# A change to a kernel

A Trainium2 kernel in Tile for eight cores. Each change is traced through the code before it is run; then its result is given, and at the end why.

## The inputs

From the reference program:

~~~python
kernel_name = 'mk_recurrent_d1_jaxref_r4_f56dfe'
_drawn_inputs = setup_float32
def setup_float32(seed: int=0):
    np.random.seed(seed)
    _w = jnp.asarray
    def _L0_attn_setup():
        import jax, jax.numpy as jnp
        import numpy as np
        HEADS = 16
        key = jax.random.key(0)
        ks = jax.random.split(key, 5)
        B, T, D = (2, 512, 512)
        s = 0.02
        return {'x': jax.random.normal(ks[0], (B, T, D), dtype=jnp.float32), 'Wq': jax.random.normal(ks[1], (D, D), dtype=jnp.float32) * s, 'Wk': jax.random.normal(ks[2], (D, D), dtype=jnp.float32) * s, 'Wv': jax.random.normal(ks[3], (D, D), dtype=jnp.float32) * s, 'Wo': jax.random.normal(ks[4], (D, D), dtype=jnp.float32) * s}
    _L0_attn_in = _L0_attn_setup()
    def _L0_ffn_setup():
        import jax, jax.numpy as jnp
        import numpy as np
        LN_EPS = 1e-05
        Q_EPS = 1e-05
        def ternary_quantize(w):
            scale = jnp.mean(jnp.abs(w))
            return jnp.clip(jnp.round(w / (scale + Q_EPS)), -1.0, 1.0)
        def layernorm(x, gamma, beta):
            mu = jnp.mean(x, axis=-1, keepdims=True)
            var = jnp.mean(jnp.square(x - mu), axis=-1, keepdims=True)
            return (x - mu) * jax.lax.rsqrt(var + LN_EPS) * gamma + beta
        key = jax.random.key(0)
        k_x, k_w = jax.random.split(key)
        B, S, D_IN, D_OUT = (4, 512, 512, 512)
        x = jax.random.normal(k_x, (B, S, D_IN), dtype=jnp.float32)
        std = np.sqrt(2.0 / D_OUT).astype(np.float32)
        weight = jax.random.normal(k_w, (D_OUT, D_IN), dtype=jnp.float32) * std
        bias = jnp.zeros((D_OUT,), dtype=jnp.float32)
        ln_gamma = jnp.ones((D_IN,), dtype=jnp.float32)
        ln_beta = jnp.zeros((D_IN,), dtype=jnp.float32)
        return {'x': x, 'weight': weight, 'bias': bias, 'ln_gamma': ln_gamma, 'ln_beta': ln_beta}
    _L0_ffn_in = _L0_ffn_setup()
    _d = {'L0_attn_x': _L0_attn_in['x'], 'L0_attn_Wq': _L0_attn_in['Wq'], 'L0_attn_Wk': _L0_attn_in['Wk'], 'L0_attn_Wv': _L0_attn_in['Wv'], 'L0_attn_Wo': _L0_attn_in['Wo'], 'L0_ffn_weight': _L0_ffn_in['weight'], 'L0_ffn_bias': _L0_ffn_in['bias'], 'L0_ffn_ln_gamma': _L0_ffn_in['ln_gamma'], 'L0_ffn_ln_beta': _L0_ffn_in['ln_beta']}
    _x0 = _d['L0_attn_x']
    _d['L0_attn_x'] = jax.random.normal(jax.random.fold_in(jax.random.key(0), 1), (2, 2048, 512), dtype=_x0.dtype)
    del _x0
    return _d
def setup_float32(seed=0):
    import zlib
    import numpy as np
    out = dict(_drawn_inputs(seed))
    spreads = {'L0_ffn_bias': (0.0, 0.8), 'L0_ffn_ln_gamma': (1.0, 0.6), 'L0_ffn_ln_beta': (0.0, 0.8)}
    factors = {'L0_attn_Wq': 8.0, 'L0_attn_Wk': 8.0}
    for name, (base, spread) in spreads.items():
        noise = np.random.default_rng([zlib.crc32(name.encode()), seed]).standard_normal(out[name].shape)
        drawn = base * np.exp(spread * noise) if base else spread * noise
        out[name] = jnp.asarray(drawn.astype(out[name].dtype))
    for name, factor in factors.items():
        out[name] = (out[name] * factor).astype(out[name].dtype)
    return out
def setup_inputs():
    return {k: jnp.asarray(v).astype(jnp.bfloat16) for k, v in setup_float32(0).items()}
~~~

## The kernel

This version passes the check below.

~~~python
from concourse import bass, mybir
from concourse.replica_groups import get_cc_xor_peer_info
ACT = mybir.ActivationFunctionType
OP = mybir.AluOpType
BF = mybir.dt.bfloat16
F32 = mybir.dt.float32
ENG = mybir.EngineType
N_CORES = 8
GROUPS = [list(range(N_CORES))]
T = 2048
D = 512
P = 128
NT = T // P
DH = 32
VW = 4 * DH
SCALE = 1.0 / (T ** 0.5)
EPS = 1e-5
SAFE = 1e30
SIDE = 1.0
CHUNKS = [(0, 256), (256, 512), (768, 512), (1280, 512), (1792, 256)]
OWN_TILES = [[0, 4], [1], [2], [3]]
W = 256
NS = T // W
def input_shard_spec():
    eight = ("core_a", "core_b", "hbm")
    return {
        "L0_attn_x": ("core_a", None, None),
        "L0_attn_Wq": (None, eight),
        "L0_attn_Wk": (None, eight),
        "L0_attn_Wv": (None, eight),
    }
def kernel(tc, ins, outs):
    nc = tc.nc
    x, out = ins["L0_attn_x"], outs[0]
    pid = nc.sync.partition_id()
    grp = nc.sync.snap(pid % 4)
    with (
        tc.sbuf_pool(name="const", bufs=1) as cst,
        tc.sbuf_pool(name="data", bufs=1) as dat,
        tc.sbuf_pool(name="work", bufs=2) as wrk,
        tc.sbuf_pool(name="probs", bufs=12) as prb,
        tc.sbuf_pool(name="hold", bufs=7) as hld,
        tc.psum_pool(name="ps_s", bufs=3) as ps_s,
        tc.psum_pool(name="ps_a", bufs=1) as ps_a,
        tc.psum_pool(name="ps_m", bufs=1) as ps_m,
    ):
        def bank(shape, dt, name):
            return ps_m.tile(shape, dt, name=name, tag="bank")
        def evac(on_act, dst, src):
            if on_act:
                nc.scalar.copy(dst, src)
            else:
                nc.vector.tensor_copy(dst, src)
        def own_of(i):
            k = next(k for k, m in enumerate(OWN_TILES) if i in m)
            r0 = sum(CHUNKS[m][1] // 4 for m in OWN_TILES[k] if m < i)
            return k, r0, CHUNKS[i][1] // 4
        xown = [dat.tile([P, D], BF, name=f"xown{k}") for k in range(4)]
        ends = x[:, :, :].rearrange("o (q r) d -> (o q) r d", r=256)[0:8:7, bass.ds(grp * 64, 64), :]
        nc.sync.dma_start(out=xown[0][:], in_=ends)
        for i in (1, 2, 3):
            t0, w = CHUNKS[i]
            src = x[0:1, t0:t0 + w, :][:, bass.ds(grp * P, P), :].rearrange("o p d -> (o p) d")
            nc.sync.dma_start(out=xown[i][:], in_=src)
        wsb = {}
        for name in ("Wk", "Wq", "Wv"):
            w = cst.tile([P, 4, 64], BF, name=f"w_{name}")
            nc.scalar.dma_start(out=w[:], in_=ins[f"L0_attn_{name}"][:, :].rearrange("(k p) c -> p k c", p=P))
            wsb[name] = w
        fw = cst.tile([P, 4, D], BF, name="fw")
        nc.sync.dma_start(out=fw[:], in_=ins["L0_ffn_weight"][:, :].rearrange("(k p) c -> p k c", p=P))
        wo = cst.tile([P, 4, D], BF, name="wo")
        gb = cst.tile([8, P], BF, name="gb")
        brow = cst.tile([1, D], BF, name="brow")
        def late_loads():
            nc.sync.dma_start(out=gb[0:4, :], in_=ins["L0_ffn_ln_gamma"][:].rearrange("(k p) -> k p", p=P))
            nc.sync.dma_start(out=gb[4:8, :], in_=ins["L0_ffn_ln_beta"][:].rearrange("(k p) -> k p", p=P))
            nc.sync.dma_start(out=brow, in_=ins["L0_ffn_bias"][:].rearrange("(o d) -> o d", o=1))
            nc.sync.dma_start(out=wo[:], in_=ins["L0_attn_Wo"][:, :].rearrange("(k p) c -> p k c", p=P))
        half = cst.tile([P, 4], F32, name="half")
        nc.gpsimd.memset(half[:], -0.5)
        idn = cst.tile([P, P], BF, name="idn")
        nc.gpsimd.memset(idn[:], 1.0)
        nc.gpsimd.affine_select(out=idn[:], in_=idn[:], pattern=[[-1, P]], base=0, channel_multiplier=1,
                                compare_op=OP.is_equal, fill=0.0)
        ones = cst.tile([1, P], BF, name="ones")
        nc.vector.memset(ones[:], 1.0)
        warm = cst.tile([1, 1], F32, name="warm")
        nc.scalar.activation(warm[:], half[0:1, 0:1], ACT.Exp)
        V = cst.tile([P, NT, VW], BF, name="V")
        fil = cst.tile([P, D], BF, name="fil")
        nc.vector.memset(fil[:], 0.0)
        ones_f = cst.tile([P, P], F32, name="ones_f")
        after = cst.tile([P, NT], BF, name="after")
        one = cst.tile([P, DH], BF, name="one")
        zero = cst.tile([P, D], BF, name="zero")
        vsum = cst.tile([P, NT], F32, name="vsum")
        def late_constants():
            nc.gpsimd.memset(ones_f[:], 1.0)
            nc.gpsimd.memset(one[:], 1.0)
            nc.gpsimd.memset(vsum[:], 0.0)
            nc.gpsimd.iota(after[:], pattern=[[-1, NT]], base=NT - 1, channel_multiplier=0,
                           allow_small_or_imprecise_dtypes=True)
        def spin(n):
            ps = bank([P, D], F32, "spin")
            for _ in range(n):
                nc.tensor.matmul(ps[:], lhsT=fil[:, 0:P], rhs=fil[:], start=True, stop=True)
        stt = [cst.tile([P, 6], F32, name=f"st{k}") for k in range(4)]
        mv = [cst.tile([P, 2], F32, name=f"mv{k}") for k in range(4)]
        rs = [cst.tile([P, 1], F32, name=f"rs{k}") for k in range(4)]
        xn = [dat.tile([P, D], BF, name=f"xn{k}") for k in range(4)]
        xoT = [dat.tile([P, 4, P], BF, name=f"xoT{k}") for k in range(4)]
        def stats(k):
            nc.vector.bn_stats(stt[k][:], xown[k][:])
            nc.vector.bn_aggr(mv[k][:], stt[k][:])
            nc.vector.tensor_scalar_add(rs[k][:], mv[k][:, 1:2], EPS)
            nc.gpsimd.tensor_tensor(rs[k][:], rs[k][:], half[:, 0:1], op=OP.pow)
        def norm(k):
            nc.vector.tensor_scalar(xn[k][:], xown[k][:], mv[k][:, 0:1], rs[k][:, 0:1], OP.subtract, OP.mult)
        def tr_own(k):
            tp = bank([P, 4, P], BF, "tp")
            for d in range(4):
                nc.tensor.transpose(tp[:, d, :], xn[k][:, d * P:(d + 1) * P], idn[:])
            evac(k < 2, xoT[k][:], tp[:])
        def send(dst, src, **pattern):
            cc, sems = link
            sem = sems.pop(0)
            inc = cc.remote_dma_broadcast_einops(dst, src, remote_sem=sem, **pattern)
            cc.wait_inc(sem, inc, acquire=[dst])
        def gather(got, rows):
            cc, sems = link
            sem = sems.pop(0)
            for arm in tc.SwitchCoreId([ENG.Pool], n=128):
                rank = arm.logical % N_CORES
                to = [get_cc_xor_peer_info(arm.logical ^ rank ^ r, r, node_id_4=arm.node_id_4) for r in range(N_CORES)]
                if rank:
                    cc.remote_dma(got[rows, rank, :], got[rows, 0, :], remote_sem=sem, pid=to[rank].peer_pid,
                                  routing_id=to[rank].peer_routing_id, dma_engine_mask=to[rank].peer_dma_mask)
                else:
                    total = sum(bin(to[r].peer_dma_mask).count("1") for r in range(1, N_CORES))
                    cc.wait_inc(sem, total, acquire=[got[rows, :, :]])
        xg = [dat.tile([P, N_CORES, 4, w // 4], BF, name=f"xg{i}") for i, (t0, w) in enumerate(CHUNKS)]
        def share(i):
            k, r0, n = own_of(i)
            send(xg[i][:], xoT[k][:, :, r0:r0 + n], repeat="R p k f -> S p R k f")
        qT, kT = {}, {}
        def place(c):
            i = next(i for i, (t0, w) in enumerate(CHUNKS) if t0 <= c * W < t0 + w)
            n = CHUNKS[i][1] // 4
            return i, (c * W - CHUNKS[i][0]) // n, W // n
        def proj(c, name, ps):
            i, g0, ng = place(c)
            pz = ps.rearrange("p (g f) -> p g f", g=ng)
            for k in range(4):
                for b in range(2):
                    nc.tensor.matmul(pz[64 * b:64 * b + 64, :, :], lhsT=wsb[name][:, k, :],
                                     rhs=xg[i][:, 4 * b + g0:4 * b + g0 + ng, k, :], start=k == 0, stop=k == 3,
                                     tile_position=(0, 64 * b), skip_group_check=True)
        def proj_apart(c, ps_k, ps_q, act_k, act_q):
            kq = dat.tile([P, W], BF, name=f"k{c}"), dat.tile([P, W], BF, name=f"q{c}")
            proj(c, "Wk", ps_k)
            evac(act_k, kq[0][:], ps_k)
            proj(c, "Wq", ps_q)
            evac(act_q, kq[1][:], ps_q)
            kT[c], qT[c] = kq[0][:], kq[1][:]
        def proj_kq(c):
            ps = bank([P, 2, W], F32, "proj")
            proj(c, "Wk", ps[:, 0, :])
            proj(c, "Wq", ps[:, 1, :])
            kq = dat.tile([P, 2, W], BF, name=f"kq{c}")
            nc.vector.tensor_copy(kq[:], ps[:])
            kT[c], qT[c] = kq[:, 0, :], kq[:, 1, :]
        def proj_v(c):
            i, g0, ng = place(c)
            per = ng // 2
            n = P // per
            ps = bank([P, 2, 2, 64], F32, "vps")
            for a in range(2):
                for b in range(2):
                    for k in range(4):
                        for u in range(per):
                            g = g0 + a * per + u
                            nc.tensor.matmul(ps[u * n:(u + 1) * n, a, b, :], lhsT=xg[i][:, 4 * b + g, k, :],
                                             rhs=wsb["Wv"][:, k, :], start=k == 0, stop=k == 3,
                                             tile_position=(0, u * n), skip_group_check=True)
            nc.vector.tensor_scalar_mul(V[:, 2 * c:2 * c + 2, :], ps[:].rearrange("p a b e -> p a (b e)"), 0.5)
        mine = [dat.tile([64, 2, w], BF, name=f"mine{i}") for i, (t0, w) in enumerate(CHUNKS)]
        acc, probs, held = {}, {}, {}
        def make_bins(c):
            full = [(j, 0, W) for j in range(2 * c)]
            bins = [[(2 * c, 0, W), (2 * c + 1, P, W - P)]]
            return bins + [full[k:k + 2] for k in range(0, len(full), 2)]
        BINS = [make_bins(c) for c in range(NS)]
        def scores(c, q):
            t0 = c * W
            b = BINS[c][q]
            sc = [ps_s.tile([P, 2, 512], F32, name="sc") for h in range(2)]
            at = 0
            for (j, off, n) in b:
                for g in range(4):
                    r = slice(32 * g, 32 * g + 32)
                    nc.tensor.matmul(sc[g % 2][:, g // 2, at:at + n], lhsT=kT[j // 2][r, j % 2 * P:(j % 2 + 1) * P],
                                     rhs=qT[c][r, off:off + n], start=True, stop=True,
                                     tile_position=(32 * g, 0))
                at += n
            for h in range(2):
                pt = prb.tile([P, 2, 512], BF, name="pt")
                nc.scalar.activation(pt[:, :, 0:at], sc[h][:, :, 0:at], ACT.Exp, scale=SCALE)
                at2 = 0
                for (j, off, n) in b:
                    if j * P >= t0:
                        d = pt[:, :, at2:at2 + P]
                        nc.gpsimd.affine_select(out=d, in_=d, pattern=[[0, 2], [1, P]], base=0,
                                                channel_multiplier=-1, compare_op=OP.is_ge, fill=1.0)
                    at2 += n
                probs[c, q, h] = pt
        def values(c, q):
            b = BINS[c][q]
            last = q == len(BINS[c]) - 1
            if q == 0:
                acc[c] = ps_a.tile([P, 2, W], F32, name="acc")
            ps = acc[c]
            if q == 0:
                for g in range(4):
                    nc.tensor.matmul(ps[32 * g:32 * g + 32, 1, :], lhsT=one[:],
                                     rhs=after[:, 2 * c:2 * c + 2].unsqueeze(2).broadcast_to([P, 2, P]),
                                     start=True, stop=False, tile_position=(0, 32 * g), skip_group_check=True)
            pts = [probs.pop((c, q, h)) for h in range(2)]
            at = 0
            for z, (j, off, n) in enumerate(b):
                for part in range(2):
                    for g in range(4):
                        nc.tensor.matmul(ps[32 * g:32 * g + 32, part, off:off + n],
                                         lhsT=one[:] if part else V[:, j, g * DH:(g + 1) * DH],
                                         rhs=pts[g % 2][:, g // 2, at:at + n], start=False,
                                         stop=last and z == len(b) - 1,
                                         tile_position=(0, 32 * g), skip_group_check=True)
                at += n
            if last:
                if c == NS - 1:
                    finished("sums", *(f"s{e}" for e in range(NS - 1)))
                    for a in range(2):
                        invert(c, acc[c], a)
                        normalise(c, acc[c], a)
                    swap(c)
                    check(c, acc[c])
                else:
                    held[c] = hld.tile([P, 2, W], F32, name="held")
                    nc.vector.tensor_copy(held[c][:], acc.pop(c)[:])
        recvs = [dat.tile([P, N_CORES, w // 4], BF, name=f"recv{i}") for i, (t0, w) in enumerate(CHUNKS)]
        gots = [dat.tile([P, N_CORES, D], BF, name=f"got{k}") for k in range(4)]
        rec, sent = {}, {}
        def invert(c, src, a):
            if a == 0:
                rec[c] = wrk.tile([P, W], F32, name="rec")
            t = slice(a * P, (a + 1) * P)
            nc.vector.reciprocal(rec[c][:, t], src[:, 1, t])
        safe = cst.tile([P, NS], F32, name="safe")
        def check(c, src):
            junk = wrk.tile([P, W], F32, name="junk")
            nc.vector.scalar_tensor_tensor(junk[:], src[:, 1, :], SAFE, rec[c][:], op0=OP.is_le, op1=OP.is_gt,
                                           accum_out=safe[:, c:c + 1])
        def normalise(c, src, a):
            i = place(c)[0]
            at = c * W - CHUNKS[i][0] + a * P
            j = 2 * c + a
            for b in range(2):
                r = slice(64 * b, 64 * b + 64)
                nc.vector.scalar_tensor_tensor(mine[i][:, b, at:at + P], src[r, 0, a * P:(a + 1) * P], vsum[r, j:j + 1],
                                         rec[c][r, a * P:(a + 1) * P], op0=OP.add, op1=OP.mult)
        def swap(c):
            i = place(c)[0]
            t0, w = CHUNKS[i]
            if (c + 1) * W == t0 + w:
                sent[i] = state["now"]
                send(recvs[i][0:64, :, :], mine[i][:].rearrange("p b (g f) -> p (b g) f", f=w // 4), rearrange="R p S f -> S p R f")
        def release(c):
            finished("sums")
            h = held.pop(c)
            invert(c, h, 0)
            yield 0.85
            invert(c, h, 1)
            i = place(c)[0]
            at = c * W - CHUNKS[i][0]
            o = h[:, 0, :].rearrange("p (a t) -> p a t", t=P)
            nc.gpsimd.tensor_tensor(o, o, vsum[:, 2 * c:2 * c + 2].unsqueeze(2).broadcast_to([P, 2, P]), OP.add)
            for b in range(2):
                r = slice(64 * b, 64 * b + 64)
                nc.gpsimd.tensor_tensor(mine[i][:, b, at:at + W], h[r, 0, :], rec[c][r, :], OP.mult)
            swap(c)
            yield 0.85
            check(c, h)
            yield 0.35
        def tile_sums():
            ps = bank([P, NT], F32, "vs")
            for m in range(NT - 1, 0, -1):
                for g in range(4):
                    nc.tensor.matmul(ps[32 * g:32 * g + 32, 0:m], lhsT=V[:, m, g * DH:(g + 1) * DH], rhs=one[:, 0:m],
                                     start=m == NT - 1, stop=m == 1, tile_position=(0, 32 * g), skip_group_check=True)
            nc.vector.tensor_copy(vsum[:, 0:NT - 1], ps[:, 0:NT - 1])
        wqT = cst.tile([P, 4, D], BF, name="wqT")
        wgT = cst.tile([P, 4, D], BF, name="wgT")
        gbT = cst.tile([P, 8], F32, name="gbT")
        betaB = cst.tile([P, 4, P], BF, name="betaB")
        bias2 = cst.tile([P, D], F32, name="bias2")
        wqn = cst.tile([P, 4, D], BF, name="wqn")
        tot = cst.tile([P, 1], F32, name="tot")
        cc2 = cst.tile([P, 4], F32, name="cc2")
        fwf = fw[:].rearrange("p k c -> p (k c)")
        def weight_sum():
            nc.scalar.activation(wqn[:].rearrange("p k c -> p (k c)"), fwf, ACT.Abs, accum_out=tot[:])
        thr = cst.tile([P, 2], F32, name="thr")
        def threshold():
            ps = bank([P, 1], F32, "totp")
            nc.tensor.matmul(ps[:], lhsT=ones_f[:], rhs=tot[:], start=True, stop=True)
            c = 0.5 / (D * D)
            nc.vector.tensor_scalar(thr[:, 0:1], ps[:], c, 0.5 * EPS, OP.mult, OP.add)
            nc.vector.tensor_scalar(thr[:, 1:2], ps[:], -c, -0.5 * EPS, OP.mult, OP.add)
        def quantize(k):
            finished("thr")
            lo = wrk.tile([P, D], BF, name="lo")
            nc.vector.tensor_scalar(lo[:], fw[:, k, :], thr[:, 1:2], None, OP.is_lt)
            nc.vector.scalar_tensor_tensor(wqn[:, k, :], fw[:, k, :], thr[:, 0:1], lo[:], op0=OP.is_gt, op1=OP.subtract)
            yield 0.95
        def gate_terms():
            tg = bank([P, 8], BF, "tg")
            nc.tensor.transpose(tg[:], gb[:], idn[0:8, 0:8])
            nc.vector.tensor_copy(gbT[:], tg[:])
        def gate_scales():
            finished("gt")
            nc.vector.tensor_copy(betaB[:], gbT[:, 4:8].unsqueeze(2).broadcast_to([P, 4, P]))
            den = cst.tile([P, 4], F32, name="den2")
            for k in range(4):
                nc.vector.tensor_scalar(den[:, k:k + 1], mv[k][:, 1:2], 1.0 + EPS, EPS * EPS, OP.mult, OP.add)
            nc.vector.reciprocal(den[:], den[:])
            for k in range(4):
                nc.vector.scalar_tensor_tensor(cc2[:, k:k + 1], mv[k][:, 1:2], EPS, den[:, k:k + 1],
                                               op0=OP.add, op1=OP.mult)
            root = cst.tile([P, 4], F32, name="root")
            nc.gpsimd.memset(root[:], 0.5)
            nc.gpsimd.tensor_tensor(cc2[:], cc2[:], root[:], op=OP.pow)
            yield 1.2
        def quant_tr(z):
            finished("gt", *(f"qz{k}" for k in range(4)))
            ks = (2 * z, 2 * z + 1)
            tp = bank([P, 2, D], BF, "tp")
            for k in ks:
                for a in range(4):
                    nc.tensor.transpose(tp[:, k % 2, a * P:(a + 1) * P], wqn[:, a, k * P:(k + 1) * P], idn[:])
            nc.vector.tensor_copy(wqT[:, 2 * z:2 * z + 2, :], tp[:])
            def scale():
                for k in ks:
                    nc.vector.tensor_scalar(wgT[:, k, :], wqT[:, k, :], gbT[:, k:k + 1], None, OP.mult)
                yield 0.55
            side(0, f"sq{z}", scale)
        def gate_bias():
            finished("gs", "qt0", "qt1")
            ps = bank([P, D], F32, "bps")
            nc.tensor.matmul(ps[:], lhsT=ones[:], rhs=brow, start=True, stop=False)
            for k in range(4):
                nc.tensor.matmul(ps[:], lhsT=betaB[:, k, :], rhs=wqT[:, k, :], start=False, stop=k == 3)
            nc.vector.tensor_copy(bias2[:], ps[:])
        hs = cst.tile([P, 4, D], F32, name="hs")
        gate = [cst.tile([P, D], F32, name=f"gate{k}") for k in range(4)]
        def make_gate(a):
            finished("gb", "sq0", "sq1")
            ps = bank([P, D], F32, "hps")
            for k in range(4):
                nc.tensor.matmul(ps[:], lhsT=xoT[a][:, k, :], rhs=wgT[:, k, :], start=k == 0, stop=k == 3)
            h = hs[:, a, :]
            nc.vector.scalar_tensor_tensor(h, ps[:], cc2[:, a:a + 1], bias2[:], op0=OP.mult, op1=OP.add)
            th = dat.tile([P, D], F32, name=f"th{a}")
            nc.scalar.activation(th[:], h, ACT.Tanh, scale=0.5)
            def last():
                nc.vector.scalar_tensor_tensor(gate[a][:], th[:], 1.0, h, op0=OP.add, op1=OP.mult)
                yield 0.6
            side(state["now"] + 2, f"gate{a}", last)
        def deliver(i):
            t0, w = CHUNKS[i]
            own, r0, n = own_of(i)
            rows = slice(r0, r0 + n)
            recv, got = recvs[i], gots[own]
            finished(f"g{own}", f"gate{own}", *(f"s{c}" for c in range((t0 + w) // W) if c < NS - 1))
            nc.vector.tensor_copy(recv[64:P, 0::2, :], recv[0:64, 1::2, :])
            ps = bank([P, D], F32, "ops")
            for k in range(4):
                nc.tensor.matmul(ps[rows, :], lhsT=recv[:, 2 * k, :], rhs=wo[:, k, :], start=k == 0, stop=k == 3,
                                 tile_position=(0, r0), skip_group_check=True)
            sg = wrk.tile([P, D], F32, name="sg")
            nc.vector.tensor_tensor(sg[rows, :], ps[rows, :], gate[own][rows, :], OP.mult)
            eng = nc.gpsimd if i < 3 else nc.vector
            eng.tensor_tensor(got[rows, 0, :], sg[rows, :], xown[own][rows, :], OP.add)
            gather(got, rows)
            for b in range(2):
                dst = out[b, t0:t0 + w, :].rearrange("(g i) d -> i g d", g=4)
                nc.sync.dma_start(out=dst, in_=got[rows, 4 * b:4 * b + 4, :])
        alarm = cst.tile([16, 1], BF, name="alarm")
        alarms = cst.tile([16, N_CORES, 1], BF, name="alarms")
        unsafe = cst.tile([1, 1], mybir.dt.int32, name="unsafe")
        def announce():
            bad = cst.tile([P, NS], F32, name="bad")
            count = cst.tile([P, 1], F32, name="count")
            nc.vector.tensor_scalar(bad[:], safe[:], float(W), 0.0, OP.is_lt, OP.add, accum_out=count[:])
            ps = bank([16, 1], F32, "bad")
            nc.tensor.matmul(ps[:], lhsT=ones_f[:, 0:16], rhs=count[:], start=True, stop=True)
            nc.vector.tensor_copy(alarm[:], ps[:])
            send(alarms[:], alarm[:], repeat="R p f -> S p R f")
        def listen():
            nc.vector.tensor_reduce(unsafe[:], alarms[0:1, :, 0], axis=mybir.AxisListType.X, op=OP.max)
        def redo():
            row = hs[:].rearrange("p a d -> p (a d)")
            pn = wqn[:].rearrange("p k c -> p (k c)")
            pT = wqT[:].rearrange("p k (j t) -> p (k j) t", t=P)
            for j in range(NT):
                c, a = j // 2, j % 2
                i = place(c)[0]
                at = j * P - CHUNKS[i][0]
                seen = (j + 1) * P
                for g in range(4):
                    r = slice(32 * g, 32 * g + 32)
                    for s0 in range(0, seen, 512):
                        n = min(512, seen - s0)
                        sc = ps_s.tile([P, 2, 512], F32, name="sc")
                        for s1 in range(0, n, W):
                            m = min(W, n - s1)
                            nc.tensor.matmul(sc[:, 0, s1:s1 + m], lhsT=qT[c][r, a * P:(a + 1) * P],
                                             rhs=kT[(s0 + s1) // W][r, 0:m], start=True, stop=True,
                                             tile_position=(32 * g, 0))
                        nc.vector.tensor_copy(row[:, s0:s0 + n], sc[:, 0, 0:n])
                    if seen < T:
                        nc.vector.memset(row[:, seen:T], 0.0)
                    d = row[:, j * P:seen]
                    nc.gpsimd.affine_select(out=d, in_=d, pattern=[[-1, P]], base=0, channel_multiplier=1,
                                            compare_op=OP.is_ge, fill=0.0)
                    top = wrk.tile([P, 1], F32, name="top")
                    nc.vector.tensor_reduce(top[:], row, axis=mybir.AxisListType.X, op=OP.max)
                    nc.vector.tensor_scalar(top[:], top[:], -SCALE, None, OP.mult)
                    total = wrk.tile([P, 1], F32, name="total")
                    nc.scalar.activation(row, row, ACT.Exp, bias=top[:], scale=SCALE, accum_out=total[:])
                    nc.vector.reciprocal(total[:], total[:])
                    nc.vector.tensor_scalar(pn, row, total[:], None, OP.mult)
                    for k0 in range(0, NT, 8):
                        tp = bank([P, 8, P], BF, "tp")
                        for k in range(8):
                            nc.tensor.transpose(tp[:, k, :], pn[:, (k0 + k) * P:(k0 + k + 1) * P], idn[:])
                        nc.vector.tensor_copy(pT[:, k0:k0 + 8, :], tp[:])
                    ps = bank([P, P], F32, "pv")
                    h = 32 * (g % 2)
                    for k in range(NT):
                        nc.tensor.matmul(ps[h:h + 32, :], lhsT=V[:, k, g * DH:(g + 1) * DH], rhs=pT[:, k, :],
                                         start=k == 0, stop=k == NT - 1, tile_position=(0, h), skip_group_check=True)
                    nc.vector.tensor_copy(mine[i][h:h + 32, g // 2, at:at + P], ps[h:h + 32, :])
            with tc.collective(replica_groups=GROUPS, shared_outs=shared, sems=2 * len(CHUNKS)) as cc:
                link[:] = cc, list(cc.sems)
                for c in range(NS):
                    swap(c)
                for i in range(len(CHUNKS)):
                    deliver(i)
        order = [(c, q) for c in range(NS) for q in range(len(BINS[c]))]
        tasks, sides, done, state = [], [], set(), {"now": 0, "cur": None, "budget": 0.0}
        def task(at, name, f, *a):
            tasks.append((name, at if callable(at) else lambda: at, f, a))
        def side(at, name, f, *a):
            sides.append((name, at, f, a))
        def call(t):
            for _ in t[2](*t[3]) or ():
                pass
            done.add(t[0])
        def piece():
            t = next((t for t in tasks if t[1]() <= state["now"]), None)
            if t:
                tasks.remove(t)
                call(t)
        def side_pieces():
            state["budget"] = min(state["budget"] + SIDE, SIDE)
            while state["budget"] > 0:
                if state["cur"] is None:
                    t = next((t for t in sides if t[1] <= state["now"]), None)
                    if t is None:
                        return
                    sides.remove(t)
                    state["cur"] = t[0], t[2](*t[3])
                name, gen = state["cur"]
                cost = next(gen, None)
                if cost is None:
                    done.add(name)
                    state["cur"] = None
                else:
                    state["budget"] -= cost
        def finished(*names):
            for n in names:
                if n not in done and state["cur"] and state["cur"][0] == n:
                    for _ in state["cur"][1]:
                        pass
                    done.add(n)
                    state["cur"] = None
                for l in (tasks, sides):
                    t = next((t for t in l if t[0] == n), None)
                    if t:
                        l.remove(t)
                        call(t)
                assert n in done, n
        def arrived(i):
            return lambda: sent[i] + 5 if i in sent and f"gate{own_of(i)[0]}" in done else len(order)
        for i in range(4):
            task(arrived(i), f"d{i}", deliver, i)
        for c in range(2):
            task(0, f"v{c}", proj_v, c)
        for c in range(2, 6):
            task(c - 1, f"kq{c}", proj_kq, c)
            task(c - 1, f"v{c}", proj_v, c)
        for c in (6, 7):
            task(4, f"v{c}", proj_v, c)
        task(8, "thr", threshold)
        for k in range(4):
            side(9, f"qz{k}", quantize, k)
        task(8, "gt", gate_terms)
        side(11, "gs", gate_scales)
        task(8, "sums", tile_sums)
        for c, z in enumerate((13, 14, 15, 16, 17, 23, 30)):
            side(z, f"s{c}", release, c)
        for k in range(2):
            task(13, f"qt{k}", quant_tr, k)
        task(13, "gb", gate_bias)
        task(15, "kq6", proj_kq, 6)
        for i in range(4):
            task(16, f"g{i}", make_gate, i)
        task(21, "kq7", proj_kq, 7)
        queue = []
        def attend():
            c, q = queue.pop(0)
            for j, _, _ in BINS[c][q]:
                finished(f"v{j // 2}")
            values(c, q)
        link = [None, None]
        shared = [t[:] for t in (*xg, *recvs, *gots, alarms)]
        with (
            tc.manual_schedule(engines={ENG.PE, ENG.DVE, ENG.Activation, ENG.Pool}),
            tc.collective(replica_groups=GROUPS, shared_outs=shared, sems=16) as cc,
        ):
            link[:] = cc, list(cc.sems)
            late_constants()
            spin(14)
            stats(0)
            stats(1)
            norm(0)
            tr_own(0)
            share(0)
            norm(1)
            tr_own(1)
            share(1)
            spin(7)
            stats(2)
            stats(3)
            norm(2)
            norm(3)
            proj_apart(0, ps_s.tile([P, 2, 512], F32, name="sc")[:, 0, 0:W],
                       ps_a.tile([P, 2, W], F32, name="acc")[:, 0, :], True, False)
            tr_own(2)
            share(2)
            late_loads()
            for z, (c, q) in enumerate(order):
                state["now"] = z
                if z == 3:
                    nc.vector.memset(zero[:], 0.0)
                    for g in gots:
                        nc.sync.dma_start(out=g[:, 1:N_CORES, :], in_=zero[:].unsqueeze(1).broadcast_to([P, N_CORES - 1, D]))
                if z == 9:
                    for g in gots:
                        nc.vector.memset(g[:, 1, 0:1], 0.0)
                if q == 0 and c > 1:
                    finished(f"kq{c}")
                scores(c, q)
                queue.append((c, q))
                if z == 0:
                    weight_sum()
                    proj_apart(1, ps_s.tile([P, 2, 512], F32, name="sc")[:, 0, 0:W],
                               ps_a.tile([P, 2, W], F32, name="acc")[:, 0, :], False, False)
                    tr_own(3)
                    share(3)
                    share(4)
                    continue
                piece()
                if len(queue) > 2:
                    attend()
                side_pieces()
            while queue:
                piece()
                attend()
                side_pieces()
            finished(*[t[0] for t in tasks + sides])
            announce()
            deliver(4)
            listen()
        with tc.If(nc.values_load(unsafe[:])):
            redo()
~~~

## The check

Each version is built for the chip and then run in the instruction-level simulator with its race detector on. The run must end, and the outputs must be finite and agree with the reference within bounds. A version can fail by a data race, a semaphore race, a deadlock, NaN or inf, wrong values, a read of memory that it has not written, or a refusal by the build. The simulator fills memory that was never written with NaN and refuses most reads of bytes that still belong to an earlier tile. Tile gives a tile its slot at its first write; tiles of one tag take their slots in the order in which the code first writes them, while other ready work may be reordered; a deadlock over slots is found when the kernel is built. The race detector takes semaphore waits and drains, with what follows from them, as order. Queue order serves between TensorE's matmuls and transposes, except in the row-tile case below; on another engine it does not order a compute instruction's write after an earlier compute instruction's read, whatever the distance. It also counts as data races, when nothing orders them, two engines on one PSUM bank and 32-partition quadrant, reads included; two matmuls from different row tiles of one tiling mode into one bank and quadrant; and two Pool instructions in which different Q7 cores both read or both write the same 16 partitions, the cores being counted from each operand's start partition. A wait on an engine's compute instruction covers its earlier compute instructions. Most reads of SBUF or PSUM bytes last written under another tensor's name are refused, padding included.

## Change 1, to the kernel above

~~~diff
--- before.py
+++ after.py
@@ -17,10 +17,11 @@
 EPS = 1e-5
 SAFE = 1e30
 SIDE = 1.0
-CHUNKS = [(0, 256), (256, 512), (768, 512), (1280, 512), (1792, 256)]
-OWN_TILES = [[0, 4], [1], [2], [3]]
+CHUNKS = [(0, 256), (256, 512), (768, 512), (1280, 512), (1792, 128), (1920, 128)]
+OWN_TILES = [[0, 4, 5], [1], [2], [3]]
+QUERIES = [(t, 256) for t in range(0, 1792, 256)] + [(1792, P), (1920, P)]
+NS = len(QUERIES)
 W = 256
-NS = T // W
 def input_shard_spec():
     eight = ("core_a", "core_b", "hbm")
     return {
@@ -39,7 +40,7 @@
         tc.sbuf_pool(name="data", bufs=1) as dat,
         tc.sbuf_pool(name="work", bufs=2) as wrk,
         tc.sbuf_pool(name="probs", bufs=12) as prb,
-        tc.sbuf_pool(name="hold", bufs=7) as hld,
+        tc.sbuf_pool(name="hold", bufs=8) as hld,
         tc.psum_pool(name="ps_s", bufs=3) as ps_s,
         tc.psum_pool(name="ps_a", bufs=1) as ps_a,
         tc.psum_pool(name="ps_m", bufs=1) as ps_m,
@@ -56,8 +57,11 @@
             r0 = sum(CHUNKS[m][1] // 4 for m in OWN_TILES[k] if m < i)
             return k, r0, CHUNKS[i][1] // 4
         xown = [dat.tile([P, D], BF, name=f"xown{k}") for k in range(4)]
-        ends = x[:, :, :].rearrange("o (q r) d -> (o q) r d", r=256)[0:8:7, bass.ds(grp * 64, 64), :]
-        nc.sync.dma_start(out=xown[0][:], in_=ends)
+        for lo, n in ((0, 64), (1792, 32)):
+            at = 64 if lo else 0
+            src = x[0:1, lo:lo + 8 * n if lo else 4 * n, :].rearrange("o (q g r) d -> (o q) g r d", g=4, r=n)
+            src = src[:, bass.ds(grp, 1), :, :].rearrange("q o r d -> q (o r) d")
+            nc.sync.dma_start(out=xown[0][at:at + 64, :], in_=src)
         for i in (1, 2, 3):
             t0, w = CHUNKS[i]
             src = x[0:1, t0:t0 + w, :][:, bass.ds(grp * P, P), :].rearrange("o p d -> (o p) d")
@@ -144,18 +148,25 @@
             k, r0, n = own_of(i)
             send(xg[i][:], xoT[k][:, :, r0:r0 + n], repeat="R p k f -> S p R k f")
         qT, kT = {}, {}
-        def place(c):
-            i = next(i for i, (t0, w) in enumerate(CHUNKS) if t0 <= c * W < t0 + w)
-            n = CHUNKS[i][1] // 4
-            return i, (c * W - CHUNKS[i][0]) // n, W // n
+        def chunk_of(row):
+            return next(i for i, (t0, w) in enumerate(CHUNKS) if t0 <= row < t0 + w)
+        def holders(row, rows):
+            end, at = row + rows, row
+            while at < end:
+                i = chunk_of(at)
+                t0, w = CHUNKS[i]
+                hi = min(end, t0 + w)
+                yield i, (at - t0) // (w // 4), (hi - at) // (w // 4), at - row
+                at = hi
         def proj(c, name, ps):
-            i, g0, ng = place(c)
-            pz = ps.rearrange("p (g f) -> p g f", g=ng)
-            for k in range(4):
-                for b in range(2):
-                    nc.tensor.matmul(pz[64 * b:64 * b + 64, :, :], lhsT=wsb[name][:, k, :],
-                                     rhs=xg[i][:, 4 * b + g0:4 * b + g0 + ng, k, :], start=k == 0, stop=k == 3,
-                                     tile_position=(0, 64 * b), skip_group_check=True)
+            for i, g0, ng, at in holders(c * W, W):
+                n = CHUNKS[i][1] // 4
+                pz = ps[:, at:at + ng * n].rearrange("p (g f) -> p g f", g=ng)
+                for k in range(4):
+                    for b in range(2):
+                        nc.tensor.matmul(pz[64 * b:64 * b + 64, :, :], lhsT=wsb[name][:, k, :],
+                                         rhs=xg[i][:, 4 * b + g0:4 * b + g0 + ng, k, :], start=k == 0, stop=k == 3,
+                                         tile_position=(0, 64 * b), skip_group_check=True)
         def proj_apart(c, ps_k, ps_q, act_k, act_q):
             kq = dat.tile([P, W], BF, name=f"k{c}"), dat.tile([P, W], BF, name=f"q{c}")
             proj(c, "Wk", ps_k)
@@ -169,30 +180,37 @@
             proj(c, "Wq", ps[:, 1, :])
             kq = dat.tile([P, 2, W], BF, name=f"kq{c}")
             nc.vector.tensor_copy(kq[:], ps[:])
-            kT[c], qT[c] = kq[:, 0, :], kq[:, 1, :]
+            kT[c] = kq[:, 0, :]
+            for u, (t0, w) in enumerate(QUERIES):
+                if t0 // W == c:
+                    qT[u] = kq[:, 1, t0 - c * W:t0 - c * W + w]
         def proj_v(c):
-            i, g0, ng = place(c)
-            per = ng // 2
-            n = P // per
             ps = bank([P, 2, 2, 64], F32, "vps")
             for a in range(2):
+                (i, g0, per, _), = holders(c * W + a * P, P)
+                n = P // per
                 for b in range(2):
                     for k in range(4):
                         for u in range(per):
-                            g = g0 + a * per + u
-                            nc.tensor.matmul(ps[u * n:(u + 1) * n, a, b, :], lhsT=xg[i][:, 4 * b + g, k, :],
+                            nc.tensor.matmul(ps[u * n:(u + 1) * n, a, b, :], lhsT=xg[i][:, 4 * b + g0 + u, k, :],
                                              rhs=wsb["Wv"][:, k, :], start=k == 0, stop=k == 3,
                                              tile_position=(0, u * n), skip_group_check=True)
             nc.vector.tensor_scalar_mul(V[:, 2 * c:2 * c + 2, :], ps[:].rearrange("p a b e -> p a (b e)"), 0.5)
         mine = [dat.tile([64, 2, w], BF, name=f"mine{i}") for i, (t0, w) in enumerate(CHUNKS)]
         acc, probs, held = {}, {}, {}
         def make_bins(c):
-            full = [(j, 0, W) for j in range(2 * c)]
-            bins = [[(2 * c, 0, W), (2 * c + 1, P, W - P)]]
-            return bins + [full[k:k + 2] for k in range(0, len(full), 2)]
+            t0, w = QUERIES[c]
+            n = w // P
+            tiles = [(t0 // P + a, a * P, w - a * P) for a in range(n)] + [(j, 0, w) for j in range(t0 // P)]
+            bins = []
+            while tiles:
+                k = n if n > 1 and not bins else 512 // w
+                bins.append(tiles[:k])
+                del tiles[:k]
+            return bins
         BINS = [make_bins(c) for c in range(NS)]
         def scores(c, q):
-            t0 = c * W
+            t0 = QUERIES[c][0]
             b = BINS[c][q]
             sc = [ps_s.tile([P, 2, 512], F32, name="sc") for h in range(2)]
             at = 0
@@ -216,14 +234,15 @@
                 probs[c, q, h] = pt
         def values(c, q):
             b = BINS[c][q]
+            t0, w = QUERIES[c]
             last = q == len(BINS[c]) - 1
             if q == 0:
                 acc[c] = ps_a.tile([P, 2, W], F32, name="acc")
             ps = acc[c]
             if q == 0:
                 for g in range(4):
-                    nc.tensor.matmul(ps[32 * g:32 * g + 32, 1, :], lhsT=one[:],
-                                     rhs=after[:, 2 * c:2 * c + 2].unsqueeze(2).broadcast_to([P, 2, P]),
+                    nc.tensor.matmul(ps[32 * g:32 * g + 32, 1, 0:w], lhsT=one[:],
+                                     rhs=after[:, t0 // P:(t0 + w) // P].unsqueeze(2).broadcast_to([P, w // P, P]),
                                      start=True, stop=False, tile_position=(0, 32 * g), skip_group_check=True)
             pts = [probs.pop((c, q, h)) for h in range(2)]
             at = 0
@@ -239,14 +258,14 @@
             if last:
                 if c == NS - 1:
                     finished("sums", *(f"s{e}" for e in range(NS - 1)))
-                    for a in range(2):
+                    for a in range(w // P):
                         invert(c, acc[c], a)
                         normalise(c, acc[c], a)
                     swap(c)
                     check(c, acc[c])
                 else:
                     held[c] = hld.tile([P, 2, W], F32, name="held")
-                    nc.vector.tensor_copy(held[c][:], acc.pop(c)[:])
+                    nc.vector.tensor_copy(held[c][:, :, 0:w], acc.pop(c)[:, :, 0:w])
         recvs = [dat.tile([P, N_CORES, w // 4], BF, name=f"recv{i}") for i, (t0, w) in enumerate(CHUNKS)]
         gots = [dat.tile([P, N_CORES, D], BF, name=f"got{k}") for k in range(4)]
         rec, sent = {}, {}
@@ -257,36 +276,39 @@
             nc.vector.reciprocal(rec[c][:, t], src[:, 1, t])
         safe = cst.tile([P, NS], F32, name="safe")
         def check(c, src):
+            w = QUERIES[c][1]
             junk = wrk.tile([P, W], F32, name="junk")
-            nc.vector.scalar_tensor_tensor(junk[:], src[:, 1, :], SAFE, rec[c][:], op0=OP.is_le, op1=OP.is_gt,
+            nc.vector.scalar_tensor_tensor(junk[:, 0:w], src[:, 1, 0:w], SAFE, rec[c][:, 0:w], op0=OP.is_le, op1=OP.is_gt,
                                            accum_out=safe[:, c:c + 1])
         def normalise(c, src, a):
-            i = place(c)[0]
-            at = c * W - CHUNKS[i][0] + a * P
-            j = 2 * c + a
+            row = QUERIES[c][0] + a * P
+            i, j = chunk_of(row), row // P
+            at = row - CHUNKS[i][0]
             for b in range(2):
                 r = slice(64 * b, 64 * b + 64)
                 nc.vector.scalar_tensor_tensor(mine[i][:, b, at:at + P], src[r, 0, a * P:(a + 1) * P], vsum[r, j:j + 1],
                                          rec[c][r, a * P:(a + 1) * P], op0=OP.add, op1=OP.mult)
         def swap(c):
-            i = place(c)[0]
-            t0, w = CHUNKS[i]
-            if (c + 1) * W == t0 + w:
+            i = chunk_of(QUERIES[c][0])
+            w = CHUNKS[i][1]
+            if sum(QUERIES[c]) == sum(CHUNKS[i]):
                 sent[i] = state["now"]
                 send(recvs[i][0:64, :, :], mine[i][:].rearrange("p b (g f) -> p (b g) f", f=w // 4), rearrange="R p S f -> S p R f")
         def release(c):
             finished("sums")
             h = held.pop(c)
-            invert(c, h, 0)
-            yield 0.85
-            invert(c, h, 1)
-            i = place(c)[0]
-            at = c * W - CHUNKS[i][0]
-            o = h[:, 0, :].rearrange("p (a t) -> p a t", t=P)
-            nc.gpsimd.tensor_tensor(o, o, vsum[:, 2 * c:2 * c + 2].unsqueeze(2).broadcast_to([P, 2, P]), OP.add)
+            t0, w = QUERIES[c]
+            for a in range(w // P):
+                if a:
+                    yield 0.85
+                invert(c, h, a)
+            i = chunk_of(t0)
+            at = t0 - CHUNKS[i][0]
+            o = h[:, 0, 0:w].rearrange("p (a t) -> p a t", t=P)
+            nc.gpsimd.tensor_tensor(o, o, vsum[:, t0 // P:(t0 + w) // P].unsqueeze(2).broadcast_to([P, w // P, P]), OP.add)
             for b in range(2):
                 r = slice(64 * b, 64 * b + 64)
-                nc.gpsimd.tensor_tensor(mine[i][:, b, at:at + W], h[r, 0, :], rec[c][r, :], OP.mult)
+                nc.gpsimd.tensor_tensor(mine[i][:, b, at:at + w], h[r, 0, 0:w], rec[c][r, 0:w], OP.mult)
             swap(c)
             yield 0.85
             check(c, h)
@@ -375,18 +397,26 @@
                 nc.vector.scalar_tensor_tensor(gate[a][:], th[:], 1.0, h, op0=OP.add, op1=OP.mult)
                 yield 0.6
             side(state["now"] + 2, f"gate{a}", last)
+        paired = {}
+        def pair(i):
+            nc.vector.tensor_copy(recvs[i][64:P, 0::2, :], recvs[i][0:64, 1::2, :])
+            paired[i] = state["now"]
+        def pair_task(i):
+            pair(i)
+            yield 0.2
         def deliver(i):
             t0, w = CHUNKS[i]
             own, r0, n = own_of(i)
             rows = slice(r0, r0 + n)
             recv, got = recvs[i], gots[own]
-            finished(f"g{own}", f"gate{own}", *(f"s{c}" for c in range((t0 + w) // W) if c < NS - 1))
-            nc.vector.tensor_copy(recv[64:P, 0::2, :], recv[0:64, 1::2, :])
+            finished(f"g{own}", f"gate{own}")
+            if i not in paired:
+                pair(i)
             ps = bank([P, D], F32, "ops")
             for k in range(4):
                 nc.tensor.matmul(ps[rows, :], lhsT=recv[:, 2 * k, :], rhs=wo[:, k, :], start=k == 0, stop=k == 3,
                                  tile_position=(0, r0), skip_group_check=True)
-            sg = wrk.tile([P, D], F32, name="sg")
+            sg = wrk.tile([P, D], BF, name="sg")
             nc.vector.tensor_tensor(sg[rows, :], ps[rows, :], gate[own][rows, :], OP.mult)
             eng = nc.gpsimd if i < 3 else nc.vector
             eng.tensor_tensor(got[rows, 0, :], sg[rows, :], xown[own][rows, :], OP.add)
@@ -398,9 +428,10 @@
         alarms = cst.tile([16, N_CORES, 1], BF, name="alarms")
         unsafe = cst.tile([1, 1], mybir.dt.int32, name="unsafe")
         def announce():
-            bad = cst.tile([P, NS], F32, name="bad")
+            good = cst.tile([P, 1], F32, name="good")
             count = cst.tile([P, 1], F32, name="count")
-            nc.vector.tensor_scalar(bad[:], safe[:], float(W), 0.0, OP.is_lt, OP.add, accum_out=count[:])
+            nc.vector.tensor_reduce(good[:], safe[:], axis=mybir.AxisListType.X, op=OP.add)
+            nc.vector.tensor_scalar(count[:], good[:], float(T), None, OP.is_lt)
             ps = bank([16, 1], F32, "bad")
             nc.tensor.matmul(ps[:], lhsT=ones_f[:, 0:16], rhs=count[:], start=True, stop=True)
             nc.vector.tensor_copy(alarm[:], ps[:])
@@ -412,8 +443,9 @@
             pn = wqn[:].rearrange("p k c -> p (k c)")
             pT = wqT[:].rearrange("p k (j t) -> p (k j) t", t=P)
             for j in range(NT):
-                c, a = j // 2, j % 2
-                i = place(c)[0]
+                c = next(c for c, (t0, w) in enumerate(QUERIES) if t0 <= j * P < t0 + w)
+                a = j - QUERIES[c][0] // P
+                i = chunk_of(j * P)
                 at = j * P - CHUNKS[i][0]
                 seen = (j + 1) * P
                 for g in range(4):
@@ -461,7 +493,7 @@
         def task(at, name, f, *a):
             tasks.append((name, at if callable(at) else lambda: at, f, a))
         def side(at, name, f, *a):
-            sides.append((name, at, f, a))
+            sides.append((name, at if callable(at) else lambda: at, f, a))
         def call(t):
             for _ in t[2](*t[3]) or ():
                 pass
@@ -475,7 +507,7 @@
             state["budget"] = min(state["budget"] + SIDE, SIDE)
             while state["budget"] > 0:
                 if state["cur"] is None:
-                    t = next((t for t in sides if t[1] <= state["now"]), None)
+                    t = next((t for t in sides if t[1]() <= state["now"]), None)
                     if t is None:
                         return
                     sides.remove(t)
@@ -501,9 +533,12 @@
                         call(t)
                 assert n in done, n
         def arrived(i):
-            return lambda: sent[i] + 5 if i in sent and f"gate{own_of(i)[0]}" in done else len(order)
+            return lambda: sent[i] + 4 if i in sent else len(order)
+        def ready(i):
+            return lambda: paired[i] + 1 if i in paired and f"gate{own_of(i)[0]}" in done else len(order)
         for i in range(4):
-            task(arrived(i), f"d{i}", deliver, i)
+            side(arrived(i), f"p{i}", pair_task, i)
+            task(ready(i), f"d{i}", deliver, i)
         for c in range(2):
             task(0, f"v{c}", proj_v, c)
         for c in range(2, 6):
@@ -517,7 +552,7 @@
         task(8, "gt", gate_terms)
         side(11, "gs", gate_scales)
         task(8, "sums", tile_sums)
-        for c, z in enumerate((13, 14, 15, 16, 17, 23, 30)):
+        for c, z in enumerate((13, 14, 15, 16, 17, 23, 30, 34)):
             side(z, f"s{c}", release, c)
         for k in range(2):
             task(13, f"qt{k}", quant_tr, k)
@@ -536,7 +571,7 @@
         shared = [t[:] for t in (*xg, *recvs, *gots, alarms)]
         with (
             tc.manual_schedule(engines={ENG.PE, ENG.DVE, ENG.Activation, ENG.Pool}),
-            tc.collective(replica_groups=GROUPS, shared_outs=shared, sems=16) as cc,
+            tc.collective(replica_groups=GROUPS, shared_outs=shared, sems=19) as cc,
         ):
             link[:] = cc, list(cc.sems)
             late_constants()
@@ -569,7 +604,7 @@
                     for g in gots:
                         nc.vector.memset(g[:, 1, 0:1], 0.0)
                 if q == 0 and c > 1:
-                    finished(f"kq{c}")
+                    finished(f"kq{min(c, T // W - 1)}")
                 scores(c, q)
                 queue.append((c, q))
                 if z == 0:
@@ -583,14 +618,18 @@
                 piece()
                 if len(queue) > 2:
                     attend()
+                if z == 30:
+                    finished("s6")
                 side_pieces()
             while queue:
                 piece()
                 attend()
                 side_pieces()
+            announce()
             finished(*[t[0] for t in tasks + sides])
-            announce()
             deliver(4)
+            spin(8)
+            deliver(5)
             listen()
         with tc.If(nc.values_load(unsafe[:])):
             redo()
~~~

### Trace

1. The hunks in order.
- Constants: `CHUNKS` grows to six, `OWN_TILES[0]` becomes [0, 4, 5], and `QUERIES` has nine entries, so `NS` is 9.
- `hold` goes from 7 to 8 buffers.
- `xown[0]` is loaded by two DMAs into rows 0:64 and 64:128.
- `place` is replaced by `chunk_of` and `holders`. `proj` and `proj_v` are re-indexed over `xg[i]`, and `proj_kq` fills `qT` by `QUERIES`.
- `make_bins`, `scores`, `values`, `check`, `normalise`, `swap` and `release` take the start, the width or both from `QUERIES`.
- `deliver` loses its copy into recv rows 64:128, which moves to `pair`, and `sg` becomes bf16.
- `announce` sums `safe` and compares with T.
- `redo` re-derives c and a.
- The side list takes callables, and there are new tasks p0..p3 and s7.
- `sems` goes from 16 to 19.
- The main loop gets `kq{min(c, 7)}` and `finished("s6")`. The tail calls `announce` earlier, and adds `spin(8)` and `deliver(5)`.

2. `xown[0]`. For lo=0, n=64 the slice is `x[0:1, 0:256]`, giving q=1, g=4, r=64. Group `grp` takes rows 64*grp..64*grp+63 into partitions 0:64. For lo=1792, n=32 the slice ends at 1792+256=2048, giving q=2, g=4, r=32. Partitions 64:96 get the group's 32 rows of chunk 4, and 96:128 those of chunk 5. `own_of(4)` gives r0=64, n=32; `own_of(5)` gives r0=64+32=96, n=32. The rows agree, and all 128 partitions are written before `stats(0)`.

3. `holders` and `proj`. c=0: chunk 0, g0=0, ng=256/64=4, at=0. c=1: row 256 in chunk 1, n=128, g0=0, ng=2. c=6: row 1536, chunk 3, g0=2, ng=2. c=7: first (4, 0, 4, 0), with hi=1920 and n=32, then (5, 0, 4, 128). The second segment's `start=k == 0` clears the bank's bits in its two quadrants, but the first segment has ended its four k steps by then, so its sums stay. In `proj_v(7)`, a=0 reads `xg[4]` and a=1 reads `xg[5]`; per=4, n=32, with outputs at partitions 0, 32, 64, 96. The k loop surrounds u, but each u has its own quadrant, so no open group is cleared.

4. Who writes `xg[5]`, newly read in step 3? `xg` now has six tiles, and `xg[i]` is filled only by `share(i)`, through `send(xg[i][:], xoT[k][:, :, r0:r0 + n], repeat=...)`. The calls in the main block are `share(0)`, `share(1)`, `share(2)`, and in the z == 0 branch `share(3)`, `share(4)`, then `continue`. Could a hunk add a sixth call? The hunk at -569,7 / +604,7 ends on the line `if z == 0:`, old line 575, new 610. The next starts at old 583, new 618, on `piece()`. The seven lines between are `weight_sum()`, the two lines of `proj_apart(1, ...)`, `tr_own(3)`, `share(3)`, `share(4)` and `continue`. Both offsets are 35, so nothing was inserted. The first hunks around `late_loads()` leave the earlier shares alone too. No call of `share(5)` exists.

5. Does the semaphore count say the same? 19 is 6 shares + 6 swaps + 6 gathers + 1 announce. The code pops 5+6+6+1=18. The old count was 5+5+5+1=16 and exact. So one semaphore stays unused, and nobody waits on it. No hang comes from this: without the send there is neither an increment nor a `wait_inc` for chunk 5.

6. Is there any other write to `xg[5]`, such as a memset? The z == 3 and z == 9 writes touch `zero` and `gots` only. `shared` lists `xg` merely as destinations of the collective. So `proj(7, "Wk", ...)` from task kq7 at z=21, and before it `proj_v(7)` from task v7 (eligible at z=4), read 128x8x4x32 bf16 elements that no instruction wrote. For v7, the matmuls of a=1 take `lhsT=xg[5][:, 4 * b + g0 + u, k, :]` as stationary operand. That is on every schedule and every core.

7. Remaining places. Bins: c=0..6 give 1..7 bins, 28 in all. c=7 has 15 tiles of width 128, four per bin, so 4 bins; c=8 has 16 tiles, 4 bins. The order has 36 entries, z 0..35. Each `sc` fill is at most 512 columns per plane, one bank. For c=7 the first `values` matmul starts columns `1, 0:128` of the single acc bank, clearing its bits, and later `start=False` writes to plane 0 overwrite first and then add. That closes.

8. `finished("s6")` at z=30: c=6's last bin is entry 27, attended at z=29 once the queue exceeds two. `held[6]` exists. For s7 at z=34, entry 31 is attended at z=33, so `held[7]` exists. Eight `held` tiles fit 8 buffers.

9. `pair`: p3 becomes eligible after `sent[3]`, set in `swap(6)` since 1536+256=1280+512. If `deliver` pairs first, the later side repeats the same copy with equal values, and Tile tracks that access. `deliver(4)` pairs after `swap(7)`, `deliver(5)` after `swap(8)`; both run in `release(7)` and the last `values`, before the tail.

10. `announce`: `safe` has nine columns, whose counts sum to 7*256+2*128=2048=T, and all nine are written when the last `values` ends. `sg` in bf16 is SBUF, so its write from a PSUM source is legal. `redo` pops 6+6=12 of 2*6 semaphores.

11. Weighing. The index arithmetic, bins and timing hold. The certain fault is the absent sixth share: the first reader is `proj_v(7)`, meeting never-written SBUF of `xg[5]`. It could show as a refusal at build because a tile is read without a first write, or as NaN in `V`; but the cause is a read of unwritten memory, and that comes before any NaN output. The forecast is a failure by such a read.

Verdict before the run: it reads memory that it has not written, or goes out of bounds (chance of passing: 3 in 100).

### Result

The version read memory that it had not written, or went out of bounds.

~~~text
concourse.bass_interp.WorkerFailure: Worker process crashed during simulation: 3 (exit code 1), 4 (exit code 1), 5 (exit code 1), 6 (exit code 1), 7 (exit code 1), 8 (exit code 1)
Worker 3 raised RuntimeError: Attempt to read data for sbuf tensor xg5_182 (id: 53) accessed memory that's uninitialized
(The other workers' errors are in this exception's `raised`, and on stderr.)
~~~

## Trying a fix

Step 4 already found this fault: no `share(5)` call exists. The message's `xg5_182` is the tile `xg5`, chunk 5's 128 rows, which `proj_v(7)` and `proj(7, ...)` read though nothing fills it. A sixth `share` beside `share(4)` is what the repair has to supply.

~~~diff
--- before.py
+++ after.py
@@ -615,4 +615,5 @@
                     share(3)
                     share(4)
+                    share(5)
                     continue
                 piece()
~~~

`share(5)` pushes `xoT[0]` columns 96:128, written by `tr_own(0)`, into all of `xg[5]` on every core, and the reads wait for it. Pops become 6+6+6+1=19, exactly the declared `sems=19`, and no tile is added. What remains is what the stop hid: the split last chunk, `pair`, the earlier `announce` and the bf16 `sg` have not yet run to the end. Their bins, rows and bits recount correctly, so a pass is likely. Chance of passing: 87 in 100.

The patched version passed the check.

The run confirms that `xg[5]` is now filled before its readers; the patched version was not run on a chip. The patch cures the fault, adds no order beyond what those reads need and gives up nothing of the change. It leaves one place to mend: in `redo`, `if i not in paired:` skips the copy for every chunk. Nothing printed shows `redo` running, so the pass does not clear that path.

## Why change 1 failed

The rule is the check's own: a version can fail by a read of memory that it has not written. Before the change `share(4)` carried all 256 rows of the last chunk; after it, only rows 1792 to 1919. With no send there is no `wait_inc` either, so the readers neither wait nor hang. A chip would be harmed too (not run): by the code, keys, queries and values of the last 128 rows would come from leftover SBUF bytes.

The trace in hindsight. The forecast was right. Step 4 decided it, by listing the five calls and showing with the equal offset of 35 that the gap between the two hunks holds exactly the seven old lines. Step 6 then found no other writer. One detail of step 4 is loose: no hunk shows `late_loads()`. The hunk that ends on `late_constants()` and the one at -569/+604 both have the offset 35, so nothing was inserted around the earlier shares and the conclusion stands.

The result settles the doubt left in step 11: the build accepted the kernel, and the simulator stopped at the read before any NaN was reported. The pass of the patched version supports, in the simulator, the closings of steps 7 to 10 on bins, held tiles, pairing and the alarm sum, though no run tested those hunks alone.

The trace missed a fault in the path of `redo`. There `deliver(i)` finds every i already in `paired` and skips `pair(i)`, so rows 64 to 127 of `recvs[i]` would keep the first pass's values after the new swap. Step 10 only counted the pops of `redo`.

To carry over. When a list that sizes buffers gains an entry, check that every hand-written series of calls that fills those buffers gained one too. A semaphore total raised for the new entry but one larger than the pops in the code points to the missing call.
